# A change to a kernel

A Trainium2 kernel in raw Bass. Each change is traced through the code before it is run; then its result is given, and at the end why.

## The inputs

The reference program's inputs, by name, type and shape:

~~~text
x: float32 [4096, 256]
adj: float32 [4096, 4096]
L0_gnn_weight: float32 [256, 256]
L0_gnn_bias: float32 [256]
L0_ffn_Wg: float32 [256, 8]
L0_ffn_bg: float32 [8]
L0_ffn_W1: float32 [8, 256, 256]
L0_ffn_b1: float32 [8, 256]
L0_ffn_W2: float32 [8, 256, 256]
L0_ffn_b2: float32 [8, 256]
L1_gnn_W: float32 [256, 256]
L1_gnn_b: float32 [256]
L1_ffn_router_w: float32 [256, 8]
L1_ffn_Wg: float32 [8, 256, 512]
L1_ffn_Wu: float32 [8, 256, 512]
L1_ffn_Wd: float32 [8, 512, 256]
L1_ffn_Sg: float32 [256, 512]
L1_ffn_Su: float32 [256, 512]
L1_ffn_Sd: float32 [512, 256]
~~~

## The kernel

This version passes the check below. Parts that the changes do not touch are left out, as marked.

~~~python
from contextlib import ExitStack
import concourse.bass as bass
from concourse import mybir
F32 = mybir.dt.float32
F16 = mybir.dt.float16
I32 = mybir.dt.int32
ALU = mybir.AluOpType
ACT = mybir.ActivationFunctionType
AX = mybir.AxisListType.X
P = 128
N = 4096
D = 256
E = 8
TOPK = 2
KD = D // P
NB = N // P
GB = 4
NG = NB // GB
BK = 2
NQ = NB // BK
RING = 4
GR = GB * P
SW = 2 * D + 2
TR = 2 * P
TILES = TOPK * N // TR + E
NSH = N // TR
# ... lines 27 to 33 stand in the diff
B0 = 2 * (KD * H0 + H0 // P * D)
EW0 = B0 + H0 + D
EW1 = 2 * (2 * KD * H1 + H1 // P * D)
LN_S = 2.0 ** 11
W_S = 2.0 ** 8
S_S = 2.0 ** 8
A_S = 2.0 ** 8
H_S = 2.0 ** 6
# ... lines 42 to 45 left out
class Count:
    def __init__(self, eng, sem, base):
        self.eng, self.sem, self.base, self.n = eng, sem, base, 0
    def inc(self, ins):
        ins.then_inc(self.sem, 1)
        self.n += 1
# ... lines 52 to 61 stand in the diff
        def sem(name):
            return ctx.enter_context(nc.semaphore(name))
        ps = ctx.enter_context(nc.psum_tensor("ps", [P, 8, 512], F32))
        TB, MB = 4, 6
# ... lines 66 to 68 left out
        xres = sb("xres", [P, NB, D], F32)
        wshared = sb("wshared", [P, EW1], F16)
# ... lines 71 to 73 left out
        before = sb("before", [P, P], F16)
# ... lines 75 to 85 left out
        adjh = arena[:, W_SREG + W_AF:W_G].bitcast(F16).rearrange("p (s v k r) -> p s v k r", s=RING, v=2, k=BK)
        w0 = arena[:, W_G:W_G + E * EW0 // 2].bitcast(F16)
# ... lines 88 to 105 stand in the diff
        stt = sb("stt", [P, GB, 6], F32)
        mv = sb("mv", [P, GB, 2], F32)
        ve = sb("ve", [P, GB], F32)
        rstd = sb("rstd", [P, GB], F32)
        deg = sb("deg", [P, NB], F32)
        sscale = sb("sscale", [P, NB], F32)
# ... lines 112 to 118 stand in the diff
        rk = sb("rk", [P, GB, E], F32)
        run = sb("run", [P, E], F32)
        rank = sb("rank", [P, 2, GB], F32)
        xif = sb("xif", [P, 2, GB], F32)
        xidx = sb("xidx", [P, 2, GB], I32)
# ... lines 124 to 137 left out
        tsel = sb("tsel", [P, TILES], F32)
        rowi = sb("rowi", [P, TILES], I32)
# ... lines 140 to 149 stand in the diff
        stage_hi, stage_lo = sem("stage_hi"), sem("stage_lo")
        adj_in = [sem(f"adj_in{i}") for i in range(RING)]
        adj_hi, adj_lo, adj_used = sem("adj_hi"), sem("adj_lo"), sem("adj_used")
        acc_done, acc_read = sem("acc_done"), sem("acc_read")
        dv, yi_taken, carrier = sem("dve_steps"), sem("result_rows_taken"), sem("carrier")
        ve_ready, rstd_ready = sem("ve_ready"), sem("rstd_ready")
        t_ready, xhi, xlo = sem("t_ready"), sem("xhi"), sem("xlo")
        biased = sem("biased")
        tp_done, xT_done = sem("tp_done"), sem("xT_done")
        mm_done, s_hi, s_lo = sem("mm_done"), sem("s_hi"), sem("s_lo")
        mask_ready, rank_done = sem("mask_ready"), sem("rank_done")
        idx_ready, scat, rows_free = sem("idx_ready"), sem("scattered"), sem("rows_free")
        pool_set, pool_cst, x2_mid, deg_pow = sem("pool_set"), sem("pool_cst"), sem("x2_mid"), sem("deg_pow")
        xs_out = sem("xs_out")
        tables, diff_ready, exp_ready, wt_ready = sem("tables"), sem("diff_ready"), sem("exp_ready"), sem("wt_ready")
        deg_ready, dis_ready = sem("deg_ready"), sem("dis_ready")
        padded = sem("padded")
        xg_in = [sem(f"xg_in{i}") for i in range(RING)]
        turned, xT_ready = sem("turned"), sem("xT_ready")
        g_done, u_done, down_done = sem("g_done"), sem("u_done"), sem("down_done")
# ... lines 170 to 176 stand in the diff
            if not isinstance(v, int) or v > 0:
                eng.wait_ge(s, v)
        def settled(eng):
            eng.sem_inc(carrier, 1)
# ... lines 181 to 198 left out
        STATIC = FIRST + SECOND
        BIAS_AT = len(STATIC)
        BIASES = [(1 + i % 2, a["b1"] if i < 2 else a["b2"], i % 2) for i in range(4)]
        NSTAT = len(STATIC) + 4
        EXP0 = NSTAT
        EXP1 = EXP0 + E
# ... lines 205 to 209 left out
        def sview(slot, k, h):
            return stage[:, slot, 0:k * h].rearrange("p (k h) -> p k h", k=k)
# ... lines 212 to 277 left out
        def _(sp):
# ... lines 279 to 310 left out
            for q in range(2, RING):
# ... lines 312 to 326 stand in the diff
                    v1, v2 = a["W1"][e:e + 1], a["W2"][e:e + 1]
                else:
                    v1, v2 = a["W1"][bass.ds(e, 1)], a["W2"][bass.ds(e, 1)]
                for m, v in enumerate((v1, v2)):
                    sp.dma_start(stage[:, 0, m * 512:(m + 1) * 512].rearrange("p (k h) -> p k h", k=KD),
                                 v.rearrange("o (k p) h -> p (o k) h", p=P)).then_inc(stage_in[0], 16)
            def graph(L):
                if L == 1:
                    for q in range(RING):
                        load_adj(L, 0, q)
                    for s in range(RING):
                        sp.wait_ge(y_out[s], 32 * TILES // RING)
                    load_results(0, 0, 0)
                    sp.wait_ge(yg_in[0], 16)
# ... lines 341 to 346 left out
                if L == 0:
                    for n in range(len(FIRST), len(FIRST) + 3):
# ... lines 349 to 358 stand in the diff
                        if q == 6 and L == 0:
                            load_expert0(g - 1)
                        if q == 11 and L == 1:
                            store_shared_rows(g - 1)
# ... lines 363 to 371 stand in the diff
                sp.wait_ge(xlo, g + (NG * 3 + 1))
                sp.dma_start(xs[bass.ds(g * GR, GR), :].rearrange("(b p) c -> p b c", p=P), rows[:, 0, :, 0:2 * D]).then_inc(xs_out, 16)
# ... lines 374 to 423 stand in the diff
                with sp.Fori(r0 + 1, r0 + TILES // RING) as r:
                    load_tiles(L, False, r)
# ... lines 426 to 429 left out
            def store_out(j):
                dst = out[bass.ds(j * GR, GR), :].rearrange("(b p) d -> p b d", p=P)
                src = xres[:, bass.ds(j * GB, GB), :]
                sp.wait_ge(yg_used, j + (NG + 1))
# ... lines 434 to 446 left out
        def _(act):
# ... lines 448 to 479 left out
            def support_round(L, jj, h):
                j = 2 * jj + h
                c = j + 2 * NG * L
                first = isinstance(j, int) and j == 0
                if not first:
                    support_adj(L, jj, 2 * h)
                copy_xT(c, 0)
                copy_xT(c, 1)
                support_hi(L, j, 0)
                copy_xT(c, 2)
                support_hi(L, j, 1)
                copy_xT(c, 3)
                if not (isinstance(j, int) and j == NG - 1):
                    norm_hi(c + 1, 1 - h)
                support_hi(L, j, 2)
                if not first:
                    support_adj(L, jj, 2 * h + 1)
                support_hi(L, j, 3)
# ... lines 498 to 502 left out
            def graph(L):
# ... lines 504 to 523 left out
                def group(g, q, static):
# ... lines 525 to 528 left out
                    if q == 9:
# ... lines 530 to 535 stand in the diff
                            split_static(act, n, "hi") if n < NSTAT else split_expert0(act, 0, "hi")
# ... lines 537 to 539 left out
                with act.Fori(2 - L, NG) as g:
                    for q in range(NQ):
# ... lines 542 to 552 stand in the diff
                    need(act, g_done, T - 1)
                else:
                    need(act, u_done, 2 * T - 2 * (TILES + 1))
                nc.scalar.copy(xTe[:, p, :], psTe[p]).then_inc(xT_ready, 1)
            def unit_hidden(L, n, p):
                act.wait_ge(g_done, n + 1)
                if L == 0:
                    need(act, hl_ready, n - 1)
                    nc.scalar.activation(hf[:, p, :], ps[:, p, :], ACT.Gelu,
                                         scale=1 / (LN_S * W_S)).then_inc(h_ready, 1)
# ... lines 563 to 569 left out
            def experts(L):
                T0, rounds = TILES * L, (TILES + NSH * L) // RING
                nu = 1 + L
                def round_of(r, e=None, nxt=True):
                    for u in range(RING):
                        T = 4 * r + u
                        for q in range(nu):
                            if q == 0 and (nxt or u < RING - 1):
                                tile_xT(L, T + 1, (u + 1) % 2)
                            unit_hidden(L, unit(L, T, q), (u * nu + q) % 2)
# ... lines 580 to 589 stand in the diff
                        round_of(r + r0, 2 * r)
                    r0 += NSH // RING - 1
# ... lines 592 to 599 left out
        def _(pe):
# ... lines 601 to 646 left out
            def support_round(L, jj, h):
                j = 2 * jj + h
                c = j + 2 * NG * L
                def k_before(i):
                    if not (isinstance(j, int) and j == 0):
                        k_block(L, j - 1, 1 - h, i)
                turn(c, 0, h)
                turn(c, 1, h)
                k_before(0)
                support_mm(L, c, j, 0)
                turn(c, 2, h)
                support_mm(L, c, j, 1)
                k_before(1)
                turn(c, 3, h)
                support_mm(L, c, j, 2)
                k_before(2)
                support_mm(L, c, j, 3)
                k_before(3)
# ... lines 665 to 681 left out
            def graph(L):
# ... lines 683 to 692 left out
                with pe.Fori(1, NG) as g:
                    for q in range(NQ):
# ... lines 695 to 704 left out
                        for kk in range(BK):
                            b = q * BK + kk
                            mm = graph_k(L, q % RING, kk, b, b == 0, b == NB - 1,
# ... lines 708 to 713 stand in the diff
                route_scores(L, NG - 1, 2)
                route_ranks(L, NG - 1)
            def tile_turn(T, r, u):
                pe.wait_ge(xg_in[u], 16 * r + 16)
                need(pe, xT_ready, T - 1)
                for v in range(2 * KD):
                    for b in range(2):
                        mm = pe.transpose(psTe[u % 2][:, v * TR + b * P:v * TR + (b + 1) * P],
                                          xg[:, u, b, v * P:(v + 1) * P], ident[:, :])
                mm.then_inc(turned, 1)
# ... lines 724 to 745 left out
            def unit_up(L, T, tp, q, up_, w, off):
                n = unit(L, T, q)
                if q == 0:
                    pe.wait_ge(xT_ready, T + 1)
                if L == 0:
                    need(pe, h_ready, n - 1)
                    hidden(up_, tp, w, off, H0, q, off + B0).then_inc(g_done, 1)
                else:
                    need(pe, sg_ready, n - (TILES + 1))
                    hidden(up_, tp, w, off, H1, q, None).then_inc(g_done, 1)
                    need(pe, h_ready, n - 1)
                    hidden(2 + up_, tp, w, off + c1, H1, q, None).then_inc(u_done, 1)
# ... lines 758 to 781 left out
            def experts(L):
                base = TILES * L
                last = base + TILES + (NSH if L else 0)
# ... lines 785 to 798 stand in the diff
                                unit_down(L, T - 1, (u - 1) % 2, nu - 1, (i - 1) % 2, *of[u])
                def routed(r, rr, nxt=True):
                    regs = experts_of(L, rr)
                    round_of(r, [(w, c) for c in regs], True, nxt)
# ... lines 803 to 817 stand in the diff
                    pe.wait_ge(tables, 2)
                    pe.wait_ge(stage_lo, EXP1 + 3 * E)
                    regs = experts_of(1, 0, 1)
# ... lines 821 to 823 left out
                regs = routed(last // RING - 1, TILES // RING - 1, False)
# ... lines 825 to 828 left out
            experts(1)
# ... lines 830 to 838 stand in the diff
                return ap.rearrange("p (n o) -> p n o", o=1).to_broadcast(shape)
            def adj_lo_of(L, n, s):
                dve.wait_ge(adj_hi, n + 1)
                v.scalar_tensor_tensor(adjh[:, s, 1], adjf[:, s], A_S, adjh[:, s, 0], ALU.mult,
                                       ALU.subtract).then_inc(adj_lo, 1)
            def norm_stats(st, blk, c):
                settled(dve)
                for i in range(GB):
                    ins = v.bn_stats(stt[:, i, :], xres[:, bass.ds(blk + i, 1), :])
# ... lines 848 to 855 left out
            def norm_rows(st, blk, c):
                dve.wait_ge(rstd_ready, c + 1)
                need(dve, xlo, c)
                for i in range(GB):
                    ins = v.tensor_scalar(tn[:, i, :], xres[:, bass.ds(blk + i, 1), :].rearrange("p o d -> p (o d)"),
                                          mv[:, i, 0:1], rstd[:, i:i + 1], ALU.subtract, ALU.mult)
                ins.then_inc(t_ready, 1)
            def norm_lo(c, slot):
                dve.wait_ge(xhi, c + 1)
                v.scalar_tensor_tensor(rows[:, slot, :, D:2 * D], tn[:, :, :], LN_S, rows[:, slot, :, 0:D], ALU.mult,
                                       ALU.subtract).then_inc(xlo, 1)
            def support_lo(L, j, i):
                b = GB * j + i
                dve.wait_ge(s_hi, NB * L + GB * j + (i + 1))
                v.scalar_tensor_tensor(Sx[:, bass.ds(b, 1), D + 2:2 * D + 2], ps[:, MB + i % 2:MB + i % 2 + 1, 0:D],
                                       sscale[:, bass.ds(b, 1)], Sx[:, bass.ds(b, 1), 0:D], ALU.mult,
# ... lines 872 to 889 stand in the diff
                j = 2 * jj + h
                c = j + 2 * NG * L
                first = isinstance(j, int) and j == 0
                more = not (isinstance(j, int) and j == NG - 1)
                if not first:
# ... lines 895 to 901 stand in the diff
                    norm_rows(None, GB * (j + 1), c + 1)
                support_lo(L, j, 1)
                if more:
                    norm_lo(c + 1, 1 - h)
                support_lo(L, j, 2)
                if not first:
                    adj_lo_of(L, 2 * j + (L * NBUN + 1), 2 * h + 1)
                support_lo(L, j, 3)
            def route_read(L, g):
# ... lines 911 to 918 left out
                dve.wait_ge(acc_read, GB * g + (NB * L + GB))
            def route_choose(L, g, st):
                dve.wait_ge(mm_done, GB * (g + (2 * L + 1) * NG) + GB)
                shp = [P, GB, E]
# ... lines 923 to 926 left out
                else:
                    st.inc(v.tensor_scalar(lg[:, :, :], raw, sc, None, ALU.mult))
# ... lines 929 to 937 stand in the diff
                    st.wait()
                    st.inc(v.tensor_reduce(rr[:, c, :], eqt[:, :, :], AX, ALU.max))
                    st.wait()
                    st.inc(v.tensor_tensor(oh[:, c, gs, :], bc(desc[:, :], shp, 1), bc(rr[:, c, :], shp, 2),
                                           ALU.is_equal))
                    st.wait()
                    if c == 0:
# ... lines 945 to 950 stand in the diff
                shp = [P, GB, E]
                st.inc(v.tensor_tensor(rk[:, :, :], psR[:, 0:GB * E].rearrange("p (b e) -> p b e", b=GB),
                                       bc(run[:, :], shp, 1), ALU.add))
                st.wait()
                st.inc(v.tensor_tensor(run[:, :], psR[:, GB * E:(GB + 1) * E], run[:, :], ALU.add))
                for c in range(TOPK):
                    st.inc(v.tensor_tensor(eqt[:, :, :], rk[:, :, :], oh[:, c, gs, :], ALU.mult))
                    st.wait()
                    st.inc(v.tensor_reduce(rank[:, c, :], eqt[:, :, :], AX, ALU.add))
                    st.wait()
# ... lines 961 to 965 left out
            def route(L, g, part):
                c = g + (2 * L + 1) * NG
                b0 = AT[L]["route"] + LR * g
# ... lines 969 to 975 left out
                elif part == 3:
# ... lines 977 to 986 stand in the diff
                    st.inc(ins)
                    st.wait()
# ... lines 989 to 1006 left out
                do(v.tensor_scalar(woff[:, :, 1:RING + 1], of_round, float(E - 1), float(ew), ALU.min, ALU.mult))
# ... lines 1008 to 1025 stand in the diff
                    adj_lo_of(L, L * NBUN, 0)
                    adj_lo_of(L, L * NBUN + 1, 1)
# ... lines 1028 to 1035 stand in the diff
                    for n in range(len(FIRST)):
                        split_static(dve, n, "lo")
# ... lines 1038 to 1047 left out
                with dve.Fori(1, NG // 2 - 1) as jj:
                    support_round(L, jj, 0)
                    support_round(L, jj, 1)
                support_round(L, NG // 2 - 1, 0)
# ... lines 1052 to 1058 stand in the diff
                        split_expert0(dve, g - 1, "lo")
                    adj_lo_of(L, layer_bundle(L, g, q), q % RING)
# ... lines 1061 to 1066 left out
                with dve.Fori(2 - L, NG) as g:
                    for q in range(NQ):
# ... lines 1069 to 1077 stand in the diff
                need(dve, hl_ready, n - 1)
                v.scalar_tensor_tensor(hf[:, p, :], ps[:, 2 + p, :], 1 / (LN_S * W_S), sg[:, p, :], ALU.mult,
                                       ALU.mult).then_inc(h_ready, 1)
            def unit_lo(n, p):
                dve.wait_ge(hh_ready, n + 1)
                v.scalar_tensor_tensor(hs[:, p, 1, :], hf[:, p, :], H_S, hs[:, p, 0, :], ALU.mult,
                                       ALU.subtract).then_inc(hl_ready, 1)
# ... lines 1085 to 1091 stand in the diff
                if rr is None:
                    x_b = xres[:, bass.ds(2 * T - 2 * TILES, 2), :]
# ... lines 1094 to 1100 stand in the diff
                nu = 1 + L
                ahead = NSH // RING if L else 0
                def round_of(r, shared, prev, e=None):
                    for u in range(RING):
                        T = 4 * r + u
                        for q in range(nu):
                            i = nu * u + q
                            n = unit(L, T, q)
                            if L:
                                unit_mul(n, i % 2)
                            if q == 0 and not shared:
                                result_rows(T, r - ahead, u)
                            unit_lo(n, i % 2)
                            if q == 0:
                                before_ = prev if u == 0 else "shared" if shared else "routed"
                                if before_ == "shared":
                                    tile_y(L, T - 1, (u - 1) % RING)
                                elif before_ == "routed":
                                    tile_y(L, T - 1, (u - 1) % RING, r - ahead - (1 if u == 0 else 0))
                            if e is not None and i % 4 < 3:
# ... lines 1121 to 1126 stand in the diff
                round_of(r0, False, "shared" if L else None)
                with dve.Fori(r0 + 1, rend) as r:
# ... lines 1129 to 1135 stand in the diff
            v.memset(run[:, :], 0.0)
            v.memset(Sx[:, :, D:D + 2], 1.0)
# ... lines 1138 to 1141 left out
            v.tensor_copy(ltf[:, :, :], lti[:, :, :]).then_inc(cst, 1)
            dve.wait_ge(cst, 2)
            v.tensor_scalar(ltf[:, :, :], ltf[:, :, :], 0.0, None, ALU.is_gt).then_inc(cst, 1)
            dve.wait_ge(cst, 3)
            graph(0)
            experts(0)
            graph(1)
# ... lines 1149 to 1158 stand in the diff
            pool.sem_inc(rows_free, 1)
            g_.memset(ident[:, :], 0.0)
# ... lines 1161 to 1164 left out
            g_.memset(neghalf[:, :], -0.5).then_inc(pool_set, 1)
# ... lines 1166 to 1170 left out
            g_.iota(desci[:, :], [[-1, E]], base=E, channel_multiplier=0)
# ... lines 1172 to 1178 stand in the diff
                g_.tensor_tensor(rstd[:, :], ve[:, :], neghalf[:, 0:GB], ALU.pow).then_inc(rstd_ready, 1)
            def add_bias(L, j):
                pool.wait_ge(t_ready, j + 2 * NG * L + 1)
                x4 = xres[:, bass.ds(GB * j, GB), :]
                g_.tensor_tensor(x4, x4, bias[L][:, :].rearrange("p (o d) -> p o d", o=1).to_broadcast([P, GB, D]),
                                 ALU.add).then_inc(biased, 1)
            def scatters(L, g):
# ... lines 1186 to 1210 stand in the diff
                    scatters(L, g)
                if L == 0:
                    pool.wait_ge(deg_ready, 1)
                    g_.tensor_tensor(deg[:, :], deg[:, :], neghalf[:, 0:NB], ALU.pow).then_inc(deg_pow, 1)
            def scatter_result(L, t, u):
# ... lines 1216 to 1222 stand in the diff
                t0 = (TILES + NSH) * L
# ... lines 1224 to 1226 left out
                for s in range(RING):
                    pool.wait_ge(y_out[s], 32 * TILES * (L + 1) // RING)
# ... lines 1229 to 1249 left out
~~~

## The check

Each version is built for the chip and then run in the instruction-level simulator with its race detector on. The run must end, and the outputs must be finite and agree with the reference within bounds. A version can fail by a data race, a semaphore race, a deadlock, NaN or inf, wrong values, a read of memory that it has not written, or a refusal by the build. The simulator fills memory that was never written with NaN and refuses most reads of bytes that still belong to an earlier tile. The race detector takes semaphore waits and drains, with what follows from them, as order. Queue order serves between TensorE's matmuls and transposes, except in the row-tile case below; on another engine it does not order a compute instruction's write after an earlier compute instruction's read, whatever the distance. It also counts as data races, when nothing orders them, two engines on one PSUM bank and 32-partition quadrant, reads included; two matmuls from different row tiles of one tiling mode into one bank and quadrant; and two Pool instructions in which different Q7 cores both read or both write the same 16 partitions, the cores being counted from each operand's start partition. A wait on an engine's compute instruction covers its earlier compute instructions. Most reads of SBUF or PSUM bytes last written under another tensor's name are refused, padding included.

## Change 1, to the kernel above

~~~diff
--- before.py
+++ after.py
@@ -27,7 +27,7 @@
 REGION = N + TR
 SPARE = E * REGION
 XROWS = SPARE + E * TR
-RW = 2 * D + 2
+RW = 2 * D + 4
 YROWS = TOPK * N + 2 * E * TR
 H0 = 256
 H1 = 512
@@ -52,10 +52,10 @@
     def wait(self):
         self.eng.wait_ge(self.sem, self.base + self.n)
 def build(nc, a, out):
-    xd = [nc.dram_tensor(f"expert_rows{L}", (XROWS, RW), F16, kind="Internal").ap() for L in (0, 1)]
-    yd = [nc.dram_tensor(f"expert_out{L}", (YROWS, D), F32, kind="Internal").ap() for L in (0, 1)]
+    xd = nc.dram_tensor("expert_rows", (XROWS, RW // 2), F32, kind="Internal").ap()
+    yd = nc.dram_tensor("expert_out", (YROWS, D), F32, kind="Internal").ap()
     xs = nc.dram_tensor("shared_rows", (N, 2 * D), F16, kind="Internal").ap()
-    zpad = nc.dram_tensor("padding_rows", (E * TR, RW), F16, kind="Internal").ap()
+    zpad = nc.dram_tensor("padding_rows", (E * TR, RW // 2), F32, kind="Internal").ap()
     with ExitStack() as ctx:
         def sb(name, shape, dt):
             return ctx.enter_context(nc.sbuf_tensor(name, shape, dt))
@@ -88,18 +88,20 @@
         w1 = arena[:, 0:E * EW1 // 2].bitcast(F16)
         stage = sb("stage", [P, 3, 1024], F32)
         ROWS = 2 * GB * RW // 2
-        fb = sb("fb", [P, 3 * 1024 + 8 + RING * RW + 1024], F32)
-        sg = fb[:, 0:1024].rearrange("p (s c) -> p s c", s=2)
+        sg = sb("sg", [P, 2, 512], F32)
+        hf = sb("hf", [P, 2, 512], F32)
+        fb = sb("fb", [P, ROWS + 1024 + RING * RW + 1024], F32)
         rows = fb[:, 0:ROWS].bitcast(F16).rearrange("p (s b c) -> p s b c", s=2, b=GB)
-        hf = fb[:, 1024:2048].rearrange("p (s c) -> p s c", s=2)
+        rows32 = fb[:, 0:ROWS].rearrange("p (s b c) -> p s b c", s=2, b=GB)
         o = ROWS
         tn = fb[:, o:o + 1024].rearrange("p (b c) -> p b c", b=GB)
         hs = fb[:, o:o + 1024].bitcast(F16).rearrange("p (s v c) -> p s v c", s=2, v=2)
         o += 1024
         xg = fb[:, o:o + RING * RW].bitcast(F16).rearrange("p (s b c) -> p s b c", s=RING, b=2)
+        xg32 = fb[:, o:o + RING * RW].rearrange("p (s b c) -> p s b c", s=RING, b=2)
         o += RING * RW
         xTe = fb[:, o:o + 1024].bitcast(F16).rearrange("p (s c) -> p s c", s=2)
-        xT = xTe[:, 0].rearrange("p (s c) -> p s c", s=2)
+        xT = xTe[:, 1].rearrange("p (s c) -> p s c", s=2)
         yo = [v.rearrange("p (s b c) -> p s b c", s=RING, b=2)
               for v in (arena[:, 0:2048], arena[:, E * EW1 // 2:E * EW1 // 2 + 2048])]
         yg = arena[:, W_G:W_G + 4096].rearrange("p (s b j c) -> p s b j c", s=2, b=GB, j=TOPK)
@@ -112,7 +114,7 @@
         escale = sb("escale", [P, NB], F32)
         lg = sb("lg", [P, GB, E], F32)
         eqt = sb("eqt", [P, GB, E], F32)
-        m12 = sb("m12", [P, 2, NB], F32)
+        m12 = sb("m12", [P, 2, GB], F32)
         rr = sb("rr", [P, 2, GB], F32)
         oh = sb("oh", [P, 2, NB, E], F32)
         mk = sb("mk", [P, GB + 1, E], F16)
@@ -140,10 +142,12 @@
         woff = sb("woff", [P, TILES // RING, 8], I32)
         padi = sb("padi", [P, E], I32)
         tokidx = sb("tokidx", [P, TOPK, NB], I32)
-        padcol = sb("padcol", [P, 4 * E], I32)
+        padcol = sb("padcol", [P, 4 * E, 2], I32)
         yi = sb("yi", [P, RING, 2], I32)
-        wt = sb("wt", [P, 3, NB], F32)
-        zeros = sb("zeros", [P, 2 * D], F16)
+        wt = sb("wt", [P, 2, GB], F32)
+        et = sb("et", [P, GB], F32)
+        yw = sb("yw", [P, RING, 2], F32)
+        zeros = sg[:, 0, 0:D]
         x_in = [sem(f"x_in{i}") for i in range(4)]
         bias_in, cst = sem("bias_in"), sem("cst")
         stage_in = [sem(f"stage_in{i}") for i in range(3)]
@@ -170,7 +174,7 @@
         sg_ready, h_ready, hh_ready, hl_ready, y_ready = (sem(n) for n in ("sg_ready", "h_ready", "hh_ready", "hl_ready", "y_ready"))
         y_out = [sem(f"y_out{i}") for i in range(RING)]
         yg_in = [sem(f"yg_in{i}") for i in range(2)]
-        yg_used, rows_indexed, w0_zeroed = sem("yg_used"), sem("rows_indexed"), sem("bias_columns_zeroed")
+        yg_used, yg_summed, rows_indexed, w0_zeroed = sem("yg_used"), sem("yg_summed"), sem("rows_indexed"), sem("bias_columns_zeroed")
         out_done = sem("out_done")
         block = ctx.enter_context(nc.Block())
         def need(eng, s, v):
@@ -312,15 +316,17 @@
                 load_adj(0, 0, q)
             load_x(2, 2 * GB, 4 * GB)
             load_x(3, 4 * GB, NB)
-            def fixed_pads():
-                col = padcol[:, :].bitcast(F16).rearrange("p (e c) -> p e c", c=2)
-                z = zeros[:, :].rearrange("p (o c) -> p o c", o=1).to_broadcast([P, 2 * E, 2 * D])
-                sp.wait_ge(cst, 3)
-                for dst, half in ((zpad, 0), (xd[0][SPARE:, :], 1), (xd[1][SPARE:, :], 1)):
-                    d = dst.rearrange("(e p) c -> p e c", p=P)
-                    sp.dma_start(d[:, :, 0:2 * D], z).then_inc(padded, 16)
-                    with nc.allow_non_contiguous_dma(reason="one index per row"):
-                        sp.dma_start(d[:, :, 2 * D:RW], col[:, 2 * half * E:2 * (half + 1) * E]).then_inc(padded, 16)
+            def fixed_pads(i):
+                if i == 0:
+                    sp.wait_ge(cst, 3)
+                dst = (zpad if i < 4 else xd[SPARE:, :]).rearrange("(e p) c -> p e c", p=P)
+                e0 = 4 * (i % 4)
+                z = zeros.rearrange("p (o c) -> p o c", o=1).to_broadcast([P, 4, D])
+                sp.dma_start(dst[:, e0:e0 + 4, 0:D], z).then_inc(padded, 16)
+                if i % 4 == 3:
+                    col = padcol[:, 2 * E * (i // 4):2 * E * (i // 4 + 1), :].bitcast(F32)
+                    with nc.allow_non_contiguous_dma(reason="one index and weight per row"):
+                        sp.dma_start(dst[:, :, D:RW // 2], col).then_inc(padded, 16)
             def load_expert0(e):
                 sp.wait_ge(stage_lo, e + EXP0)
                 if isinstance(e, int):
@@ -349,10 +355,11 @@
                         load_static(n)
                     for q in range(NQ):
                         load_adj(0, 1, q)
+                        if q % 2:
+                            fixed_pads(q // 2)
                         for n, at in LOAD_AT.items():
                             if at == q:
                                 load_static(n) if n < NSTAT else load_expert0(0)
-                    fixed_pads()
                 with sp.Fori(2 - L, NG) as g:
                     for q in range(NQ):
                         load_adj(L, g, q)
@@ -363,9 +370,11 @@
                 if L == 0:
                     load_expert0(E - 1)
                 if L == 1:
+                    sp.wait_ge(xs_out, 16 * (NG - 1) + 1)
+                    load_tiles(1, True, 0)
                     store_shared_rows(NG - 1)
             def load_results(L, j, s):
-                src = yd[L][bass.ds(j * (TOPK * GR), TOPK * GR), :].rearrange("(b p j) d -> p b j d", p=P, j=TOPK)
+                src = yd[bass.ds(j * (TOPK * GR), TOPK * GR), :].rearrange("(b p j) d -> p b j d", p=P, j=TOPK)
                 need(sp, yg_used, j + (NG * L - 1))
                 sp.dma_start(yg[:, s], src).then_inc(yg_in[s], 16)
             def store_shared_rows(g):
@@ -374,50 +383,50 @@
             def pads(L):
                 sp.wait_ge(tables, L + 1)
                 if L == 0:
-                    sp.wait_ge(padded, 16 * 6)
+                    sp.wait_ge(padded, 16 * 10)
                 _, regs = nc.values_load_multi_w_load_instructions(
                     padi[0:1, :], engines=(mybir.EngineType.SP,), min_val=0, max_val=SPARE,
                     skip_runtime_bounds_check_because=IN_RANGE)
                 for e, r in enumerate(regs):
-                    sp.dma_start(xd[L][bass.ds(r, TR), :], zpad[e * TR:(e + 1) * TR, :]).then_inc(padded, 16)
+                    sp.dma_start(xd[bass.ds(r, TR), :], zpad[e * TR:(e + 1) * TR, :]).then_inc(padded, 16)
                 sp.wait_ge(rows_free, NG * (L + 1) + 1)
-                sp.wait_ge(padded, 16 * (6 + E * (L + 1)))
-            def load_tiles(L, shared, r, weights=lambda u: None):
+                sp.wait_ge(padded, 16 * (10 + E * (L + 1)))
+            def load_tiles(L, shared, r, weights=None):
                 base = 0 if L == 0 else TILES
                 if not shared:
                     _, regs = nc.values_load_multi_w_load_instructions(
                         rowi[0:1, bass.ds(r * RING - (NSH if L else 0), RING)], engines=(mybir.EngineType.SP,),
                         min_val=0, max_val=XROWS - TR, skip_runtime_bounds_check_because=IN_RANGE)
                 for u in range(RING):
-                    src = xs[bass.ds((4 * r + u) * TR, TR), :] if shared else xd[L][bass.ds(regs[u], TR), :]
+                    if shared:
+                        dst, src = xg[:, u, :, 0:2 * D], xs[bass.ds((4 * r + u) * TR, TR), :]
+                    else:
+                        dst, src = xg32[:, u], xd[bass.ds(regs[u], TR), :]
                     if shared or isinstance(r, int):
                         need(sp, turned, 4 * r + (u + base - RING + 1))
                     else:
                         sp.wait_ge(yi_taken, 4 * r + (u - RING + 1 + (TILES - NSH if L else 0)))
-                    sp.dma_start(xg[:, u, :, 0:2 * D if shared else RW],
-                                 src.rearrange("(b p) c -> p b c", p=P)).then_inc(xg_in[u], 16)
-                    weights(u)
+                    sp.dma_start(dst, src.rearrange("(b p) c -> p b c", p=P)).then_inc(xg_in[u], 16)
+                    if weights:
+                        weights(u, r)
             def experts(L):
                 if L == 1:
                     sp.wait_ge(xs_out, 16 * NG + 1)
-                    sp.wait_ge(s_lo, 2 * NB)
-                    sp.wait_ge(acc_done, 2 * NB)
-                    def shared_round(r):
-                        def weights(u):
-                            for i in (2 * u, 2 * u + 1):
-                                m, k2 = i % 4, i // 4
-                                if m == 3:
-                                    continue
-                                e = 2 * r + k2
-                                k = KD if m < 2 else H1 // P
-                                src = a[("Wg", "Wu", "Wd")[m]][bass.ds(e, 1)].rearrange("o (k p) h -> p (o k) h", p=P)
-                                first = isinstance(e, int) and e == 0
-                                sp.wait_ge(stage_lo, EXP1 if first else 3 * e + (EXP1 - 2 + m))
-                                sp.dma_start(sview(m, k, 1024 // k), src).then_inc(stage_in[m], 16)
+                    def weights(u, r):
+                        for i in (2 * u, 2 * u + 1):
+                            m, k2 = i % 4, i // 4
+                            if m == 3:
+                                continue
+                            e = 2 * r + k2
+                            k = KD if m < 2 else H1 // P
+                            src = a[("Wg", "Wu", "Wd")[m]][bass.ds(e, 1)].rearrange("o (k p) h -> p (o k) h", p=P)
+                            first = isinstance(e, int) and e == 0
+                            sp.wait_ge(stage_lo, EXP1 if first else 3 * e + (EXP1 - 2 + m))
+                            sp.dma_start(sview(m, k, 1024 // k), src).then_inc(stage_in[m], 16)
+                    for u in range(RING):
+                        weights(u, 0)
+                    with sp.Fori(1, NSH // RING) as r:
                         load_tiles(1, True, r, weights)
-                    shared_round(0)
-                    with sp.Fori(1, NSH // RING) as r:
-                        shared_round(r)
                 pads(L)
                 r0 = (NSH if L else 0) // RING
                 load_tiles(L, False, r0)
@@ -530,6 +539,8 @@
                         route_xT(L, g - 1, 2)
                     if q == 12 and L == 0 and not static:
                         split_expert0(act, g - 1, "hi")
+                    if q == 12:
+                        route_exp(L, g - 1)
                     adj_split(L, g, q)
                     for n in static:
                         if SPLIT_AT[n] == q:
@@ -542,11 +553,15 @@
                         group(g, q, ())
                 if L == 0:
                     split_expert0(act, E - 1, "hi")
+                if L == 1:
+                    tile_xT(1, TILES, 0)
                 route_hi(L, NG - 1)
                 route_xT(L, NG - 1, 0)
                 route_xT(L, NG - 1, 2)
-                act.wait_ge(diff_ready, L + 1)
-                nc.scalar.activation(wt[:, 2, :], wt[:, 0, :], ACT.Exp).then_inc(exp_ready, 1)
+                route_exp(L, NG - 1)
+            def route_exp(L, g):
+                act.wait_ge(diff_ready, g + (NG * L + 1))
+                nc.scalar.activation(et[:, :], et[:, :], ACT.Exp).then_inc(exp_ready, 1)
             def tile_xT(L, T, p):
                 act.wait_ge(turned, T + 1)
                 if L == 0:
@@ -580,10 +595,9 @@
                             i = nu * u + q
                             if e is not None and i % 4 < 3:
                                 split_expert1(act, e + i // 4, i % 4, "hi")
-                tile_xT(L, T0, 0)
+                if L == 0:
+                    tile_xT(L, T0, 0)
                 r0 = T0 // RING
-                if L == 1:
-                    act.wait_ge(rows_free, 2 * NG + 1)
                 round_of(r0, 0 if L else None)
                 if L == 1:
                     with act.Fori(1, NSH // RING) as r:
@@ -708,6 +722,11 @@
                                          GB * g + (NB * L - GB + 1) if b == 0 else None)
                         if q < NQ - 1:
                             mm.then_inc(adj_used, 1)
+                if L == 1:
+                    tile_turn(TILES, TILES // RING, 0)
+                    pe.wait_ge(acc_read, 2 * NB)
+                    for q in range(2):
+                        unit_up(1, TILES, 0, q, q, wshared, 0)
                 route_turn(L, NG - 1, 0)
                 route_scores(L, NG - 1, 0)
                 route_turn(L, NG - 1, 2)
@@ -785,14 +804,15 @@
                 nu = 1 + L
                 pe.wait_ge(idx_ready, NG * (L + 1))
                 w = w1 if L else w0
-                def round_of(r, of, prev, nxt=True):
+                def round_of(r, of, prev, nxt=True, started=False):
                     for u in range(RING):
                         T = 4 * r + u
                         if nxt or u < RING - 1:
                             tile_turn(T + 1, r + (u + 1) // RING, (u + 1) % RING)
                         for q in range(nu):
                             i = nu * u + q
-                            unit_up(L, T, u % 2, q, i % 2, *of[u + 1])
+                            if not (started and u == 0):
+                                unit_up(L, T, u % 2, q, i % 2, *of[u + 1])
                             if q:
                                 unit_down(L, T, u % 2, q - 1, (i - 1) % 2, *of[u + 1])
                             elif u or prev:
@@ -803,15 +823,15 @@
                     return regs
                 sh = [(wshared, 0)] * (RING + 1)
                 r0 = base // RING
-                pe.wait_ge(acc_read, NB * (L + 1))
-                tile_turn(base, r0, 0)
-                if L == 0:
+                if L == 0:
+                    pe.wait_ge(acc_read, NB)
+                    tile_turn(base, r0, 0)
                     pe.wait_ge(tables, 1)
                     pe.wait_ge(stage_lo, EXP1)
                     regs = experts_of(0, 0, 1)
                     round_of(r0, [(w, c) for c in regs], False)
                 else:
-                    round_of(r0, sh, False)
+                    round_of(r0, sh, False, started=True)
                     with pe.Fori(r0 + 1, r0 + NSH // RING) as r:
                         round_of(r, sh, True)
                     r0 += NSH // RING
@@ -830,9 +850,9 @@
         @block.vector
         def _(dve):
             v = nc.vector
-            LS, LC, LP = 2, 12, 8
-            LR = LS + LC + LP
-            LE = (17, 17)
+            LS, LC, LP, LWT = 2, 12, 8, 2
+            LR = LS + LC + LP + LWT
+            LE = (15, 15)
             def bc(ap, shape, at):
                 if at == 1:
                     return ap.rearrange("p (o n) -> p o n", o=1).to_broadcast(shape)
@@ -872,18 +892,17 @@
                                        ALU.subtract).then_inc(s_lo, 1)
             at0 = NG * (LS + LR) + LE[0]
             AT = [dict(sup=L * at0, route=L * at0 + NG * LS, end=L * at0 + NG * (LS + LR)) for L in (0, 1)]
-            def combine(L, jj, h):
+            def combine(L, jj, h, summed):
                 j = 2 * jj + h
-                dve.wait_ge(yg_in[h], 16 * jj + 16 * (1 + NG // 2 * L))
-                for c in range(TOPK):
-                    for i in range(GB):
-                        x_i = xres[:, bass.ds(GB * j + i, 1), :].rearrange("p o d -> p (o d)")
-                        ins = v.scalar_tensor_tensor(x_i, yg[:, h, i, c, :], wt[:, c, bass.ds(GB * j + i, 1)], x_i,
-                                                     ALU.mult, ALU.add)
-                    if c == 0:
-                        ins.then_inc(x2_mid, 1)
-                        dve.wait_ge(x2_mid, j + 1 + NG * L)
-                ins.then_inc(yg_used, 1)
+                x4 = xres[:, bass.ds(GB * j, GB), :]
+                if summed:
+                    dve.wait_ge(yg_summed, j)
+                    v.tensor_tensor(x4, x4, yg[:, h, :, 0, :], ALU.add).then_inc(yg_used, 1)
+                else:
+                    dve.wait_ge(yg_in[h], 16 * jj + 16 * (1 + NG // 2 * L))
+                    v.tensor_tensor(x4, x4, yg[:, h, :, 0, :], ALU.add).then_inc(x2_mid, 1)
+                    dve.wait_ge(x2_mid, j + 1 + (1 if L else 0))
+                    v.tensor_tensor(x4, x4, yg[:, h, :, 1, :], ALU.add).then_inc(yg_used, 1)
                 if L == 0:
                     dve.wait_ge(yg_used, j + 1)
             def support_round(L, jj, h):
@@ -895,7 +914,7 @@
                     adj_lo_of(L, 2 * j + L * NBUN, 2 * h)
                 if more:
                     if L == 1:
-                        combine(0, jj + h, 1 - h)
+                        combine(0, jj + h, 1 - h, True)
                     norm_stats(Count(dve, dv, AT[L]["sup"] + 2 * (j + 1)), GB * (j + 1), c + 1)
                 support_lo(L, j, 0)
                 if more:
@@ -929,9 +948,9 @@
                 st.wait()
                 gs = bass.ds(GB * g, GB)
                 for c in range(TOPK):
-                    st.inc(v.tensor_reduce(m12[:, c, gs], lg[:, :, :], AX, ALU.max))
+                    st.inc(v.tensor_reduce(m12[:, c, :], lg[:, :, :], AX, ALU.max))
                     st.wait()
-                    mb = m12[:, c, gs].rearrange("p (n o) -> p n o", o=1).to_broadcast(shp)
+                    mb = m12[:, c, :].rearrange("p (n o) -> p n o", o=1).to_broadcast(shp)
                     st.inc(v.tensor_tensor(eqt[:, :, :], lg[:, :, :], mb, ALU.is_equal))
                     st.wait()
                     st.inc(v.tensor_tensor(eqt[:, :, :], eqt[:, :, :], bc(desc[:, :], shp, 1), ALU.mult))
@@ -945,6 +964,14 @@
                         st.inc(v.scalar_tensor_tensor(lg[:, :, :], oh[:, 0, gs, :], -FAR, lg[:, :, :], ALU.mult, ALU.add))
                         st.wait()
                 v.tensor_tensor(mk[:, 0:GB, :], oh[:, 0, gs, :], oh[:, 1, gs, :], ALU.add).then_inc(mask_ready, 1)
+                v.tensor_tensor(et[:, :], m12[:, 1, :], m12[:, 0, :], ALU.subtract).then_inc(diff_ready, 1)
+            def route_weights(L, g, st):
+                dve.wait_ge(exp_ready, g + (NG * L + 1))
+                st.inc(v.tensor_scalar(wt[:, 1, :], et[:, :], 1.0, None, ALU.add))
+                st.wait()
+                st.inc(v.reciprocal(wt[:, 0, :], wt[:, 1, :]))
+                st.wait()
+                v.tensor_tensor(wt[:, 1, :], et[:, :], wt[:, 0, :], ALU.mult).then_inc(wt_ready, 1)
             def route_place(L, g, st):
                 dve.wait_ge(rank_done, g + (NG * L + 1))
                 gs = bass.ds(GB * g, GB)
@@ -977,10 +1004,14 @@
                     st = Count(dve, dv, b0 + LS)
                     route_choose(L, g, st)
                     assert st.n == LC, st.n
-                else:
+                elif part == 4:
                     st = Count(dve, dv, b0 + LS + LC)
                     route_place(L, g, st)
                     assert st.n == LP, st.n
+                else:
+                    st = Count(dve, dv, b0 + LS + LC + LP)
+                    route_weights(L, g, st)
+                    assert st.n == LWT, st.n
             def route_end(L):
                 st = Count(dve, dv, AT[L]["end"])
                 def do(ins):
@@ -1008,18 +1039,10 @@
                 do(v.tensor_copy(woff[:, 1:, 0:1], woff[:, :TILES // RING - 1, RING:RING + 1]))
                 v.scalar_tensor_tensor(padi[:, :], e9[:, 0:E], float(REGION), run[:, :], ALU.mult,
                                        ALU.add).then_inc(tables, 1)
-                v.tensor_tensor(wt[:, 0, :], m12[:, 1, :], m12[:, 0, :], ALU.subtract).then_inc(diff_ready, 1)
-                dve.wait_ge(exp_ready, L + 1)
-                do(v.tensor_scalar(wt[:, 1, :], wt[:, 2, :], 1.0, None, ALU.add))
-                do(v.reciprocal(wt[:, 0, :], wt[:, 1, :]))
-                v.tensor_tensor(wt[:, 1, :], wt[:, 2, :], wt[:, 0, :], ALU.mult).then_inc(wt_ready, 1)
-                if L == 0:
+                if L == 0:
+                    dve.wait_ge(tables, 1)
                     v.memset(run[:, :], 0.0)
                     v.tensor_scalar(deg[:, :], deg[:, :], 1 / A_S, EPS_DEG, ALU.mult, ALU.add).then_inc(deg_ready, 1)
-                    dve.wait_ge(deg_pow, 1)
-                    v.tensor_scalar(sscale[:, :], deg[:, :], S_S / (LN_S * W_S), None, ALU.mult)
-                    v.tensor_scalar(escale[:, :], deg[:, :], 1 / (S_S * A_S), None, ALU.mult).then_inc(dis_ready, 1)
-                    dve.wait_ge(dis_ready, 1)
                 assert st.n == LE[L], st.n
             def graph(L):
                 def two_adj():
@@ -1028,8 +1051,12 @@
                 if L == 0:
                     dve.wait_ge(x_in[0], 16)
                 else:
+                    dve.wait_ge(deg_pow, 1)
+                    v.tensor_scalar(sscale[:, :], deg[:, :], S_S / (LN_S * W_S), None, ALU.mult)
+                    v.tensor_scalar(escale[:, :], deg[:, :], 1 / (S_S * A_S), None, ALU.mult).then_inc(dis_ready, 1)
+                    dve.wait_ge(dis_ready, 1)
                     two_adj()
-                    combine(0, 0, 0)
+                    combine(0, 0, 0, False)
                 norm_stats(Count(dve, dv, AT[L]["sup"]), 0, 2 * NG * L)
                 norm_rows(None, 0, 2 * NG * L)
                 if L == 0:
@@ -1052,7 +1079,7 @@
                 support_round(L, NG // 2 - 1, 1)
                 dve.wait_ge(biased, NG * (L + 1))
                 def group(g, q, static):
-                    for part, pos in enumerate((3, 5, 7, 10, 11)):
+                    for part, pos in enumerate((3, 5, 7, 10, 11, 12)):
                         if q == pos:
                             route(L, g - 1, part)
                     if q == 13 and L == 0 and not static:
@@ -1069,9 +1096,10 @@
                         group(g, q, ())
                 if L == 0:
                     split_expert0(dve, E - 1, "lo")
-                for part in range(5):
+                for part in range(6):
                     route(L, NG - 1, part)
-                route_end(L)
+                if L == 0:
+                    route_end(L)
             def unit_mul(n, p):
                 dve.wait_ge(u_done, n - (TILES - 1))
                 dve.wait_ge(sg_ready, n - (TILES - 1))
@@ -1085,7 +1113,9 @@
             def result_rows(T, rr, u):
                 dve.wait_ge(turned, T + 1)
                 need(dve, y_out[u], 32 * rr)
-                v.tensor_copy(yi[:, u, :], xg[:, u, :, 2 * D:RW].bitcast(I32)).then_inc(yi_taken, 1)
+                row_end = xg[:, u, :, 2 * D:RW]
+                v.tensor_copy(yw[:, u, :], row_end[:, :, 2:4].bitcast(F32))
+                v.tensor_copy(yi[:, u, :], row_end[:, :, 0:2].bitcast(I32)).then_inc(yi_taken, 1)
             def tile_y(L, T, u, rr=None):
                 dve.wait_ge(down_done, unit(L, T, L) + 1)
                 src = ps[:, MB + u % 2, :].rearrange("p (b d) -> p b d", b=2)
@@ -1094,7 +1124,11 @@
                     v.scalar_tensor_tensor(x_b, src, 1 / (H_S * W_S), x_b, ALU.mult, ALU.add).then_inc(y_ready, 1)
                 else:
                     need(dve, y_out[u], 32 * rr)
-                    v.tensor_scalar(yo[L][:, u], src, 1 / (H_S * W_S), None, ALU.mult).then_inc(y_ready, 1)
+                    dve.wait_ge(yi_taken, RING * rr + u + 1)
+                    for b in range(2):
+                        ins = v.tensor_scalar(yo[L][:, u, b], src[:, b], yw[:, u, b:b + 1], 1 / (H_S * W_S),
+                                              ALU.mult, ALU.mult)
+                    ins.then_inc(y_ready, 1)
             def experts(L):
                 T0 = TILES * L
                 r0, rend = T0 // RING, (T0 + TILES + NSH * L) // RING
@@ -1121,6 +1155,7 @@
                                 split_expert1(dve, e + i // 4, i % 4, "lo")
                 if L:
                     round_of(r0, True, None, 0)
+                    route_end(1)
                     with dve.Fori(1, NSH // RING) as r:
                         round_of(r + r0, True, "shared", 2 * r)
                     r0 += NSH // RING
@@ -1129,7 +1164,7 @@
                     round_of(r, False, "routed")
                 tile_y(L, RING * rend - 1, RING - 1, rend - 1 - ahead)
             dve.wait_ge(pool_cst, 1)
-            v.memset(zeros[:, :], 0.0).then_inc(cst, 1)
+            v.memset(zeros, 0.0).then_inc(cst, 1)
             v.memset(sscale[:, :], S_S / (LN_S * W_S))
             v.memset(escale[:, :], 1 / (S_S * A_S))
             v.memset(mk[:, :, :], 0.0)
@@ -1149,10 +1184,10 @@
             experts(1)
             dve.wait_ge(y_ready, 2 * TILES + NSH)
             for h in range(2):
-                combine(1, 0, h)
+                combine(1, 0, h, False)
             with dve.Fori(1, NG // 2) as jj:
                 for h in range(2):
-                    combine(1, jj, h)
+                    combine(1, jj, h, False)
         @block.gpsimd
         def _(pool):
             g_ = nc.gpsimd
@@ -1172,7 +1207,8 @@
             g_.iota(e9i[:, :], [[1, E + 1]], base=0, channel_multiplier=0)
             g_.iota(tioi[:, :], [[1, TILES]], base=0, channel_multiplier=0)
             g_.iota(tokidx[:, :, :], [[1, TOPK], [TOPK * P, NB]], base=0, channel_multiplier=TOPK)
-            g_.iota(padcol[:, :], [[P, 4 * E]], base=TOPK * N, channel_multiplier=1)
+            g_.memset(padcol[:, :, 1], 0)
+            g_.iota(padcol[:, :, 0], [[P, 4 * E]], base=TOPK * N, channel_multiplier=1)
             g_.iota(lti[:, :, :], [[1, E], [-1, E]], base=0, channel_multiplier=0).then_inc(pool_cst, 1)
             def norm(c):
                 pool.wait_ge(ve_ready, c + 1)
@@ -1186,25 +1222,43 @@
                 pool.wait_ge(xlo, g + ((2 * L + 1) * NG + 1))
                 settled(pool)
                 g_.tensor_copy(rows[:, 1, :, 0:2 * D], rows[:, 0, :, 0:2 * D])
-                g_.tensor_copy(rows[:, :, :, 2 * D:RW].bitcast(I32).rearrange("p s b o -> p s (b o)"),
-                               tokidx[:, :, bass.ds(GB * g, GB)]).then_inc(rows_indexed, 1)
+                g_.tensor_copy(rows[:, :, :, 2 * D:2 * D + 2].bitcast(I32).rearrange("p s b o -> p s (b o)"),
+                               tokidx[:, :, bass.ds(GB * g, GB)])
+                pool.wait_ge(wt_ready, g + (NG * L + 1))
+                settled(pool)
+                g_.tensor_copy(rows[:, :, :, 2 * D + 2:RW].bitcast(F32).rearrange("p s b o -> p s (b o)"),
+                               wt[:, :, :]).then_inc(rows_indexed, 1)
                 pool.wait_ge(rows_indexed, g + (NG * L + 1))
                 pool.wait_ge(idx_ready, g + (NG * L + 1))
                 settled(pool)
                 for c in range(TOPK):
                     for i in range(GB):
-                        g_.indirect_dma_start(xd[L][:, :], bass.IndirectOffsetOnAxis(xidx[:, c, i:i + 1], axis=0),
-                                              rows[:, c, i, :], None).then_inc(scat, 16)
+                        g_.indirect_dma_start(xd[:, :], bass.IndirectOffsetOnAxis(xidx[:, c, i:i + 1], axis=0),
+                                              rows32[:, c, i, :], None).then_inc(scat, 16)
                 pool.wait_ge(scat, 16 * 2 * GB * (g + (NG * L + 1)))
                 pool.sem_inc(rows_free, 1)
+            def sum_results(jj, h):
+                pool.wait_ge(yg_in[h], 16 * jj + 16)
+                settled(pool)
+                g_.tensor_tensor(yg[:, h, :, 0, :], yg[:, h, :, 0, :], yg[:, h, :, 1, :],
+                                 ALU.add).then_inc(yg_summed, 1)
             def graph(L):
                 norm(2 * NG * L)
                 if L == 0:
                     g_.memset(w0.rearrange("p (e c) -> p e c", e=E)[:, :, B0:EW0], 0.0).then_inc(w0_zeroed, 1)
                     pool.wait_ge(bias_in, 16 * 3)
-                with pool.Fori(0, NG - 1) as j:
+                else:
+                    sum_results(0, 1)
+                def support_round(jj, h, last=False):
+                    j = 2 * jj + h
                     add_bias(L, j)
                     norm(j + (2 * NG * L + 1))
+                    if L == 1 and not last:
+                        sum_results(jj + 1, h)
+                with pool.Fori(0, NG // 2 - 1) as jj:
+                    support_round(jj, 0)
+                    support_round(jj, 1)
+                support_round(NG // 2 - 1, 0, True)
                 add_bias(L, NG - 1)
                 with pool.Fori(0, NG) as g:
                     norm(g + (2 * L + 1) * NG)
@@ -1216,7 +1270,7 @@
                 pool.wait_ge(y_ready, t + 1)
                 settled(pool)
                 for b in range(2):
-                    g_.indirect_dma_start(yd[L][:, :], bass.IndirectOffsetOnAxis(yi[:, u, b:b + 1], axis=0),
+                    g_.indirect_dma_start(yd[:, :], bass.IndirectOffsetOnAxis(yi[:, u, b:b + 1], axis=0),
                                           yo[L][:, u, b, :], None).then_inc(y_out[u], 16)
             for L in (0, 1):
                 graph(L)
~~~

### Trace

1. Hunks in order.
- `RW` 514→516 F16; `xd`, `yd` become one tensor for both layers, `xd`/`zpad` F32 of width 258.
- `sg`, `hf` leave `fb`; `rows32`, `xg32` views; `xT` moves to `xTe[:, 1]`.
- `m12`, `wt` shrink to one group; new `et`, `yw`; `padcol` gains a column; `zeros = sg[:, 0, 0:D]`; new `yg_summed`.
- SP: `fixed_pads(i)` in 8 calls; `padded` 6→10; early `load_tiles(1, True, 0)` in `graph(1)`; the `s_lo` and `acc_done` waits leave `experts(1)`.
- ACT: `route_exp` per group; `tile_xT(1, TILES, 0)` moves into `graph`; the `rows_free` wait is removed.
- PE: early `tile_turn` and two `unit_up`; `started`.
- DVE: `LWT`, `LE` 15; new `combine`; `route_weights`; scale update moves to `graph(1)`; `route_end(1)` moves into `experts`; `yw` scaling.
- Pool: weight column, `sum_results`, unrolled `support_round`.

2. Constants: NB=32, NG=8, NQ=16, TILES=40, NSH=16. ROWS=2064. `fb` = 2064+1024+2064+1024 = 6176 words against 3072+8+2056+1024 = 6160. Added: `sg`, `hf` 8192 B, `fb` 64 B, `padcol` 128 B, `yw` 32 B, `et` 16 B. Freed: `zeros` 1024 B, `m12` 224 B, `wt` 352 B. Net about 6.8 KB per partition; the arena size is left out, so no total can be formed. `rows[..., 2*D+2:RW]` starts at byte 1028, row pitch 1032, both multiples of 4.

3. `padded`: odd q = 1..15 gives i = 0..7, one DMA each, plus one at i=3 and i=7: 10 DMAs, matching `16 * 10`. `dst` has 16 row blocks; e0 = 0, 4, 8, 12 covers them. `col` is [P,16,2] against `dst[:, :, 256:258]`. After `pads(0)` the count is 16·18, after `pads(1)` 16·26, and every wait names the total issued.

4. Can ACT write `sg` while the zero DMAs read it? `sg` serves layer 1 (`sg_ready`, `unit_mul`). SP passes `padded >= 160` in `pads(0)` before loading tiles; those reach ACT through `xg_in` and `turned`. The memset precedes the reads through `cst >= 3`, whose third increment is a later DVE instruction. `padcol[:, :, 1]` is covered by `pool_cst` on the last iota, which DVE waits for first.

5. DVE step counts: `route_end` loses two `do`, 17→15; `route_weights` has two `st.inc`, LWT=2. LR=24 feeds `at0` and `b0` alike.

6. The `et`/`wt` chain. `diff_ready`, `exp_ready`, `wt_ready` rise once per group; waits are g+8L+1, totals 8 then 16. For group g−1, DVE increments `diff_ready` at q=10 before `adj_lo_of(q=10)`, ACT takes it at q=12, and DVE waits `exp_ready` at its q=12. ACT needs nothing from DVE's q=12 beforehand, so no cycle forms. The next DVE write of `et` follows the reads of `route_weights`, covered by later `st.wait()` calls. The next `m12` reduce follows many such waits too. Inside `route_weights` the last write of `wt[:, 1, :]` follows `st.wait()` on the reciprocal that read it.

7. Can DVE rewrite `wt` for group g while Pool still copies group g−1's? Pool's copy precedes `rows_indexed`, the scatters and `rows_free`. The rewrite of `rows[:, 0]` for group g has to follow `rows_free`, in route parts 0–2, which precede part 5; those lines are left out. Part 3 waits `mm_done` of group g, which follows the turn of those rows, so the cover reaches DVE by that path.

8. `combine` counts. `x2_mid`: `combine(0,0,0,False)` waits 1; layer 1 waits j+2 = 2..9 after increments 2..9. `yg_summed`: `sum_results(0,1)` is j=1; the loop gives (jj+1,h) = j 2..7; seven increments, and DVE waits `>= j`. `yg_in[h] >= 16*jj+16` matches the old formula at L=0. Pool's order is sum(1), add_bias(0), norm(1), sum(2), add_bias(1): DVE needs sum(j+1) before `ve_ready` of j+1, and it stands earlier. The reload of `yg[:, s]` waits `yg_used >= j−1`, which follows `yg_summed`. Pool's in-place add keeps each core on its own 16 partitions. `add_bias` and `norm` still run 8 and 8 times.

9. `run` memset in `route_end(0)`: the new `dve.wait_ge(tables, 1)` — is that the `padi` instruction? `pads(L)` waits `tables >= L+1` before reading `padi`, so one increment per layer, and it is the one that reads `run`. The scale update moved to `graph(1)` keeps `deg_pow` and `dis_ready`.

10. Early shared round on SP. `xs_out` carries a +1 offset in the passing wait `16 * NG + 1`; `16*7+1` = 113 is the total after seven stores, which covers `xs` rows 0..1023 that r=0 reads. The eighth store is issued afterwards. `need(sp, turned, 37..40)` covers the last layer-0 turns. Does the last `result_rows` read of `xg` precede the DMA? The stores waited `xlo` increments of layer 1, later DVE instructions. `weights(u, 0)` overwrites `stage` without `s_lo`/`acc_done`; SP has passed `xlo >= 32` in `store_shared_rows(7)`, which follows `route_read`'s `acc_read >= 64`.

11. Early PE work. `tile_turn(40,10,0)` waits `xg_in[0] >= 176` (ten layer-0 loads plus one) and `xT_ready >= 39`. It writes `psTe[0]` before `acc_read`; the bank of `psTe` is left out. ACT copies to `xTe[:, 0]`, disjoint from the moved `xT = xTe[:, 1]`. `unit_up` writes banks 0–3 after `acc_read >= 64`; ACT's `tile_xT` stands after its group loop and `turned >= 41` needs only the SP load, so no cycle appears. `g_done`, `u_done` counts are kept by `started`. If `psTe[0]` lay in TB, the following `route_turn(1,7,0)` comes after `xT_ready >= 41`.

12. Removed `act.wait_ge(rows_free, 17)`: it guarded `sg`/`hf` aliasing `rows`; both are now separate. `hs` aliases `tn`; ACT writes it after `h_ready` from DVE's `unit_mul`, which follows all route parts of group 7. `tile_xT(41)` writes `xTe[:, 1]` after `turned >= 42`, issued by PE after the last `route_scores`.

13. Shared `xd`, `yd`. Layer-1 scatters follow all layer-0 tile loads through `yi_taken` and DVE order with waits. Layer-1 result scatters follow `load_results(0, ·)` through `yg_in`, `yg_summed`. `pads(1)` waits `tables >= 2`; `route_end(1)` now follows one shared round, while SP's remaining shared rounds need only `turned` and `stage_lo`. PE waits `tables >= 2` after the shared rounds.

14. `yw`. `tile_y` waits `yi_taken >= 4*rr+u+1`; for L=1, rr = r−4 runs 10..19, continuing at 41. That covers the `yw` copy issued just before. The rewrite of `yw[:, u]` waits `y_out[u] >= 32*rr`, which follows `y_ready` of the earlier readers. In the routed `Fori` loops SP's reload of `xg` waits `yi_taken`, covering both copies. Padding rows carry weight 0 and zero data, all finite. The pointer scalar is SBUF F32 with one PSUM tensor input, which is legal.

15. No printed line yields a fault that is certain. Possible ones rest on unprinted lines: SBUF growth of 6.8 KB, then the bank of `psTe[0]`, then the `wt` cover. The riskiest new access is the early `tile_turn`/`unit_up` into PSUM, closed for banks 0–3 by `pe.wait_ge(acc_read, 2 * NB)`. The forecast is a pass.

Verdict before the run: it passes the check (chance of passing: 62 in 100).

### Result

The version passed the check.

## Why change 1 passed

A near version produced NaN or inf:

~~~text
NonfiniteError: fb has 4 nan elements, 0.006056201550387597%
~~~

From that version to this one (the hunks that bear on the fault; 4 others are left out):

~~~diff
--- before.py
+++ after.py
@@ -53,8 +53,8 @@
         self.eng.wait_ge(self.sem, self.base + self.n)
 def build(nc, a, out):
-    xd = nc.dram_tensor("expert_rows", (XROWS, RW), F16, kind="Internal").ap()
+    xd = nc.dram_tensor("expert_rows", (XROWS, RW // 2), F32, kind="Internal").ap()
     yd = nc.dram_tensor("expert_out", (YROWS, D), F32, kind="Internal").ap()
     xs = nc.dram_tensor("shared_rows", (N, 2 * D), F16, kind="Internal").ap()
-    zpad = nc.dram_tensor("padding_rows", (E * TR, RW), F16, kind="Internal").ap()
+    zpad = nc.dram_tensor("padding_rows", (E * TR, RW // 2), F32, kind="Internal").ap()
     with ExitStack() as ctx:
         def sb(name, shape, dt):
@@ -93,4 +93,5 @@
         fb = sb("fb", [P, ROWS + 1024 + RING * RW + 1024], F32)
         rows = fb[:, 0:ROWS].bitcast(F16).rearrange("p (s b c) -> p s b c", s=2, b=GB)
+        rows32 = fb[:, 0:ROWS].rearrange("p (s b c) -> p s b c", s=2, b=GB)
         o = ROWS
         tn = fb[:, o:o + 1024].rearrange("p (b c) -> p b c", b=GB)
@@ -98,4 +99,5 @@
         o += 1024
         xg = fb[:, o:o + RING * RW].bitcast(F16).rearrange("p (s b c) -> p s b c", s=RING, b=2)
+        xg32 = fb[:, o:o + RING * RW].rearrange("p (s b c) -> p s b c", s=RING, b=2)
         o += RING * RW
         xTe = fb[:, o:o + 1024].bitcast(F16).rearrange("p (s c) -> p s c", s=2)
@@ -397,11 +399,13 @@
                         min_val=0, max_val=XROWS - TR, skip_runtime_bounds_check_because=IN_RANGE)
                 for u in range(RING):
-                    src = xs[bass.ds((4 * r + u) * TR, TR), :] if shared else xd[bass.ds(regs[u], TR), :]
+                    if shared:
+                        dst, src = xg[:, u, :, 0:2 * D], xs[bass.ds((4 * r + u) * TR, TR), :]
+                    else:
+                        dst, src = xg32[:, u], xd[bass.ds(regs[u], TR), :]
                     if shared or isinstance(r, int):
                         need(sp, turned, 4 * r + (u + base - RING + 1))
                     else:
                         sp.wait_ge(yi_taken, 4 * r + (u - RING + 1 + (TILES - NSH if L else 0)))
-                    sp.dma_start(xg[:, u, :, 0:2 * D if shared else RW],
-                                 src.rearrange("(b p) c -> p b c", p=P)).then_inc(xg_in[u], 16)
+                    sp.dma_start(dst, src.rearrange("(b p) c -> p b c", p=P)).then_inc(xg_in[u], 16)
                     if weights:
                         weights(u, r)
@@ -1230,5 +1235,5 @@
                     for i in range(GB):
                         g_.indirect_dma_start(xd[:, :], bass.IndirectOffsetOnAxis(xidx[:, c, i:i + 1], axis=0),
-                                              rows[:, c, i, :], None).then_inc(scat, 16)
+                                              rows32[:, c, i, :], None).then_inc(scat, 16)
                 pool.wait_ge(scat, 16 * 2 * GB * (g + (NG * L + 1)))
                 pool.sem_inc(rows_free, 1)
~~~

The weakest place is the dtype under which the widened row is moved. The change appends an F32 weight to each row with `rows[:, :, :, 2 * D + 2:RW].bitcast(F32)`. The near version scattered `rows[:, c, i, :]` as F16, so each weight was read as two F16 halves. The low half is mantissa bits, and it reads as an F16 NaN when its five exponent bits are all ones and its fraction is nonzero, about 1 pattern in 32.

The message fits that operand: 4 / 0.006056% = 66048 = 128 × 516, one `rows[:, c, i, :]` in `fb`. Four NaN among 128 weights matches 1 in 32. The message does not name the instruction, so the scatter is the likely one.

This version moves `rows32[:, c, i, :]` into an F32 `xd` and loads into `xg32[:, u]`. As F32 words, the weight is finite, the index is a small pattern, and a pair of finite F16 values never has eight exponent ones.

The rule fits the message: the operand that a DMA reads is tested for NaN under its own dtype. The passing kernel's F16 rows carried only an index below `YROWS` = 12288, finite in both halves. On the chip a same-dtype copy likely moves the bytes unchanged; not run.

The trace in hindsight. The forecast was right, but not by the deciding cause: no step asked whether the weight bytes are finite under the DMA's dtype. Step 1 lists `rows32` and `xg32` without testing them; step 2 checks only alignment; step 15 names the early PSUM work as riskiest.

Steps 7, 9, 10 and 11 rested on left-out lines: the `rows_free` waits, the other `tables` increments, the order behind `xlo >= 32`, and the bank of `psTe`. The pass settles the 6832 B of SBUF growth and, for the simulator, the `psTe[0]` bank and the `wt` cover.

To carry over. When an F32 value is packed by `bitcast` into a row of F16 data, check the dtype of every DMA that moves the whole row: under an F16 view the value's low half can read as NaN, and the simulator stops on it.
